# A change to a kernel

A Trainium2 kernel in raw Bass. Each change is traced through the code before it is run; then its result is given, and at the end why.

## The inputs

The reference program's inputs, by name, type and shape:

~~~text
x: float32 [8, 384, 32, 32]
L0_conv_qkvo_w: float32 [1536, 384, 1, 1]
L0_conv_qkvo_b: float32 [1536]
L0_conv_lepe_w: float32 [384, 1, 5, 5]
L0_conv_lepe_b: float32 [384]
L0_conv_proj_w: float32 [384, 384, 1, 1]
L0_conv_proj_b: float32 [384]
L1_conv_x_proj_weight: float32 [4, 44, 384]
L1_conv_dt_projs_weight: float32 [4, 384, 12]
L1_conv_dt_projs_bias: float32 [4, 384]
L1_conv_A_logs: float32 [1536, 16]
L1_conv_Ds: float32 [1536]
L1_conv_ln_weight: float32 [384]
L1_conv_ln_bias: float32 [384]
L2_conv_offset: float32 [48, 2]
L3_conv_wq: float32 [192, 384]
L3_conv_bq: float32 [192]
L3_conv_wk: float32 [192, 384]
L3_conv_bk: float32 [192]
L3_conv_wv: float32 [384, 384]
L3_conv_bv: float32 [384]
L3_conv_w_proj: float32 [384, 384]
L3_conv_b_proj: float32 [384]
L3_conv_bn_gamma: float32 [384]
L3_conv_bn_beta: float32 [384]
L3_conv_bn_mean: float32 [384]
L3_conv_bn_var: float32 [384]
L3_conv_w_se1: float32 [96, 384]
L3_conv_b_se1: float32 [96]
L3_conv_w_se2: float32 [384, 96]
L3_conv_b_se2: float32 [384]
~~~

## The kernel

This version passes the check below. Parts that the changes do not touch are left out, as marked.

~~~python
import numpy as np
import concourse.bass as bass
from concourse import mybir
from contextlib import ExitStack
F32 = mybir.dt.float32
ACT = mybir.ActivationFunctionType
ALU = mybir.AluOpType
AX = mybir.AxisListType
B, C, HH, WW = 8, 384, 32, 32
L = HH * WW
P = 128
NC = C // P
LB = L // P
HALF = 512
HEADS, HD = 12, 32
SC0 = HD ** -0.5
GH = 4
GROUPS0 = HEADS // GH
SB = 2 * LB
TB = 2 * LB * (GH // 2)
K, R, N = 4, 12, 16
XR = R + 2 * N
GN_ = 4
SLOTS = 4
STEPS1 = K * NC * N
HELD = 6
LAG = 3
POS, CPP = 48, 8
PG = POS // 4
QK3 = 192
QC3 = QK3 // 2
SE = C // 4
SC3 = 32.0 ** -0.5
GROUPS = 32
EPS = 1e-5
VEC = {n: i for i, n in enumerate(
    ["bq", "bk", "bv", "bo", "lepe_b", "proj_b", "D0", "D1", "D2", "D3", "ln_w", "ln_b",
     "dtb0", "dtb1", "dtb2", "dtb3", "bv3", "bproj3", "gamma", "beta", "mean", "var", "bse2"])}
NV = len(VEC)
DIRS = [(1, 0), (1, 1), (0, 0), (0, 1)]
DIRS = [(1, 0), (1, 1), (0, 0), (0, 1)]
PER = STEPS1 // K
AHEAD = 1.25
S_STEPS, T_STEPS = 16, 15
def place(i):
    k, u = i // PER, i % PER
    return i, k, u // GN_ % NC, GN_ * (u // (NC * GN_)) + u % GN_
def added_by_vector(run):
    step = GN_ * run + GN_
    at = 66.0
    for g in range(GROUPS0):
        if at - GN_ <= step < at + S_STEPS:
            return False
        at += S_STEPS + T_STEPS + 1.6
    return run >= NC
def slot_used(i):
    k, n = i // N, i % N
    return PER * k + NC * GN_ * (n // GN_) + (NC - 1) * GN_ + n % GN_
def scan_events(first, last):
    out = []
# ... lines 61 to 67 left out
        for kind, lag, late in (("h", 1, 0.91), ("z", LAG, 0.92)):
# ... lines 69 to 79 left out
            out.append((u + 0.42, ("m", 0, run - (2 * per_run - NC))))
    for k in range(1, K + 1):
        ahead = -22 if k < K else -12
        if k == K and last:
            continue
        for hf in range(2):
            out.append((PER * k + ahead + 1.5 * hf + 0.44, ("x", k // K, k % K, hf)))
        out.append((PER * k + ahead + 2.5, ("W", k // K, k % K)))
        out.append((PER * k + ahead + 4.0, ("K", k // K, k % K)))
    for k in range(K + 1):
        for c in range(NC):
            for kind, late, arg in (("d", 0, 2 * c), ("d", 1, 2 * c + 1), ("l", 2, c), ("t", 4, c)):
                u = PER * k - 6 + GN_ * c + late
                if u < 0 or (k == 0 and first) or (k == K and last):
                    continue
                if u < STEPS1:
                    out.append((u + 0.45, (kind, k // K, k % K, arg)))
    for i in range(K * N + SLOTS):
        for kind, late in (("B", 1.0), ("C", 2.3)):
            at = slot_used(i - SLOTS) + late if i >= SLOTS else slot_used(i - SLOTS + K * N) - STEPS1 + late
            if (at < 0) or (i < SLOTS and first) or (i >= K * N and last) or at >= STEPS1:
                continue
            out.append((at, (kind, i // (K * N), i % (K * N))))
    return out
def last_scan_events():
    out = [(0.0, ("h", -1, STEPS1 - 1))]
    out += [(1.0 + u, ("z", -1, STEPS1 - LAG + u)) for u in range(LAG)]
    return out + [(9.0, ("y", -1, STEPS1 // GN_ - 1))]
def first_scan_events():
    out = [(0.0, ("x", 0, 0, 0)), (0.1, ("x", 0, 0, 1)), (0.2, ("W", 0, 0)), (0.25, ("K", 0, 0))]
    out += [(0.3, (kind, 0, i)) for i in range(SLOTS) for kind in "BC"]
    out += [(0.4, ("d", 0, 0, u)) for u in range(2 * NC)]
    out += [(0.5 + 0.1 * c, (kind, 0, 0, c)) for c in range(NC) for kind in "lt"]
    return out + [(0.9, ("a", 0, u)) for u in range(2)]
def norm_events(which, at):
    return [(at, ("ns", which)), (at + 1, ("nm", which)), (at + 2, ("nd", which)), (at + 2.5, ("nv", which)),
            (at + 3.5, ("ne", which)), (at + 4.5, ("nn", which))]
def late_events():
    ev = [(0.5 + 1.6 * q, ("sh", q)) for q in range(6)]
# ... lines 119 to 133 left out
        at = 38.0 + u + (3.0 if u > 4 else 0.0)
# ... lines 135 to 137 left out
    for hf in range(2):
# ... lines 139 to 146 left out
def early_events():
    ev = [(53.0 + 0.6 * c, ("xa", c)) for c in range(NC)] + [(55.0 + 0.8 * j, ("w0", j)) for j in range(3)]
    ev += norm_events("attn0", 55.0)
    ev += [(59.7 + 0.5 * i, ("qk", i)) for i in range(6)] + [(60.3 + 0.5 * i, ("Qk", i)) for i in range(6)]
    ev += [(62.6 + 0.3 * b, ("vt", b)) for b in range(LB)] + [(63.2 + 0.3 * b, ("Vt", b)) for b in range(LB)]
    ev += [(65.9, ("vz",))]
    at = 66.0
    for g in range(GROUPS0):
        for n in range(SB):
            ev += [(at + n * S_STEPS / SB, ("S", SB * g + n)), (at + n * S_STEPS / SB + 0.6, ("R", SB * g + n))]
        at += S_STEPS
        ev += [(at - 0.3, ("N", g)), (at + 0.1, ("M", g))]
        if g:
            ev += [(at - 0.2, ("tv", g - 1)), (at + 0.2, ("pv", g - 1))]
        apart = T_STEPS / TB
        for j in range(TB):
            t = at + 0.3 + apart * j
            ev += [(t, ("T", TB * g + j)), (t + 0.02, ("E", TB * g + j))]
            if j % 2:
                ev += [(t + apart + 0.01, ("V", (TB * g + j) // 2)), (t + 2 * apart + 0.01, ("Z", (TB * g + j) // 2))]
            if j % (TB // 2) == TB // 2 - 1:
                ev += [(t + 2 * apart + 0.2, ("O", 2 * g + j // (TB // 2)))]
        if g:
            ev += [(at + 0.7 + T_STEPS * j / 26, ("dw", g - 1, j)) for j in range(25)]
        at += T_STEPS + 1.6
    ev += [(at - 0.4 + 0.5 * c, ("xb", c)) for c in range(NC)] + [(at + 1.1, ("wg",))]
    ev += [(at, ("tv", NC - 1)), (at + 0.3, ("pv", NC - 1))]
    ev += [(at + 0.8 + 0.2 * j, ("dw", NC - 1, j)) for j in range(25)]
    ev += [(at + 2.9 + 0.5 * c, ("xr", c)) for c in range(NC)]
    ev += [(at + 3.1, ("xn",))]
    ev += [(at + 3.3 + 0.5 * m, ("vo", m)) for m in range(NC)] + [(at + 3.9 + 0.5 * m, ("Vo", m)) for m in range(NC)]
# ... lines 178 to 181 left out
SCAN_KINDS = ("s", "a", "h", "z", "y", "m", "x", "d", "l", "t", "W", "K", "B", "C")
NORM_KINDS = ("ns", "nm", "nd", "nv", "ne", "nn")
EARLY = frozenset(e[0] for _, e in early_events() if e[0] not in NORM_KINDS)
LATE = frozenset(e[0] for _, e in late_events() if e[0] not in NORM_KINDS)
def in_order(*groups):
    return [e for _, e in sorted((pe for g in groups for pe in g), key=lambda pe: pe[0])]
def is_late(ev):
    return ev[0] in LATE or (ev[0] in NORM_KINDS and ev[1] in ("blur", "attn3"))
def is_early(ev):
    return ev[0] in EARLY or (ev[0] in NORM_KINDS and ev[1] in ("attn0", "scan"))
# ... lines 192 to 195 left out
    side, xs, ds = None, None, None if first else (0, 2 * (NC - 1))
    seen = {("x", 0): 2, ("d", 0): 2 * NC if first else 2 * (NC - 1), ("x", 1): 0, ("d", 1): 0}
    out = []
    for ev in order:
        if ev[0] in "xd":
# ... lines 201 to 214 left out
    def __init__(self, handle, per):
        self.h, self.per = handle, per
    def at(self, img, n):
        return img * self.per + (n + 1)
def build(nc, t):
    ctx = ExitStack()
    with ctx:
        def sb(name, cols, parts=P):
            return ctx.enter_context(nc.sbuf_tensor(name, [parts, cols], F32))
        signals = []
        def sem(name, per):
            s = Signal(ctx.enter_context(nc.semaphore(name)), per)
            if per:
                signals.append(s)
            return s
# ... lines 230 to 240 left out
        gnu_t = sb("gnu_t", 40)
        gn0_t = sb("gn0_t", 40)
        ln_t = sb("ln_t", 32)
        se_t = sb("se_t", 64)
        stats = sb("stats", 48)
        stats_ln = sb("stats_ln", 48)
        rinv = sb("rinv", HALF)
        negm = sb("negm", P)
        ones = sb("ones", P)
        mx = sb("mx", 2 * GH * LB)
        own = sb("own_block", LB)
        K1 = 1024
        SIDE = 31 * K1
        R_ = sb("R", SIDE + 18816)
        ps = ctx.enter_context(nc.psum_tensor("ps", [P, 8, HALF], F32))
        ga = group_avg[:, :].rearrange("p (a b m) -> p a b m", a=NC, b=NC)
        def reg(at, words):
            return R_[:, at:at + words]
        def side(at, words):
            return R_[:, SIDE + at:SIDE + at + words]
        def vec(name, c):
            i = VEC[name] * NC + c
            return vecs[:, i:i + 1]
        def banks(b):
            return ps[:, b:b + 2, :].rearrange("p b n -> p (b n)")
        def chunks(a):
            return a.rearrange("p (c l) -> p c l", c=NC)
        def blocks(a):
            return a.rearrange("p (b c) -> p b c", b=LB)
# ... lines 270 to 276 left out
        drive = banks(6)
        xa0 = chunks(side(3072, 3 * K1))
        w0a = chunks(side(12288, NC * 3 * C))
        k4, q4, vT = chunks(side(0, 3 * K1)), chunks(side(6144, 3 * K1)), blocks(side(15744, 3 * K1))
        heads = chunks(side(9216, 3 * K1))
        pT = [side(at, K1).rearrange("p (j q) -> p j q", j=2) for at in (3072, 4096, 5120, 12288)]
        maxrow = side(13312, K1).rearrange("p (b q) -> p b q", b=LB)
        vpad = side(14336, 36 * 36)
        xn0 = chunks(side(6144, 3 * K1))
        wo0, wp0 = chunks(side(3072, NC * C)), chunks(side(3072 + NC * C, NC * C))
        gate0 = [side(12288, K1), side(13312, K1)]
        XA = chunks(side(15744, 3 * K1))
        XC = chunks(side(0, 3 * K1))
# ... lines 290 to 306 left out
        prob3 = [side(4096, K1), side(5120, K1)]
        y3 = chunks(side(6144, 3 * K1))
        wp3, wse1 = chunks(side(9216, NC * C)), chunks(side(9216 + NC * C, NC * SE))
        at3 = SIDE + 9216 + NC * (C + SE)
        wse2 = R_[0:SE, at3:at3 + C]
        wg3 = chunks(side(9216 + NC * (C + SE) + C, NC * C))
        mx4 = mx[:, :].rearrange("p (r b f) -> p r b f", r=GH, b=LB)
        qb = derived[:, 0:3]
        dsum = derived[:, 3:6]
        inv3 = derived[:, 6:9]
        cst3 = derived[:, 9:12]
        qb3 = derived[:, 12:14]
        tmp_d = derived[:, 14:20]
# ... lines 320 to 356 left out
        qk_ps = sem("qk_projected", 6)
        qk_sb = sem("qk_evacuated", 6)
        vt_ps = sem("vT_projected", LB)
        vt_sb = sem("vT_evacuated", LB)
        s_ps = sem("scores_for_max", GROUPS0 * SB)
        s_max = sem("rowmax_ready", GROUPS0 * SB)
        n_sb = sem("negmax_ready", GROUPS0)
        n_ps = sem("negmax_turned", GROUPS0)
        n_row = sem("maxrow_ready", GROUPS0)
        t_ps = sem("scoresT_ready", GROUPS0 * TB)
        t_exp = sem("probsT_ready", GROUPS0 * TB)
        pv_ps = sem("products_done", GROUPS0 * TB // 2)
        o_sb = sem("heads_ready", 2 * GROUPS0)
# ... lines 370 to 445 left out
        def img3(a, img):
            return a[img].rearrange("(c p) l -> p c l", p=P)
        def transposed(ap):
            return ap.rearrange("p (h w) -> p w h", w=WW)
        @block.sync
        def _(sp):
# ... lines 452 to 465 left out
            def scan(img, kind, k, first=False):
# ... lines 467 to 474 left out
                if kind == "B":
# ... lines 476 to 480 left out
                    row = bc_d[i // N, i % N:i % N + 1, :]
                    sp.dma_start(rows_b[i % SLOTS], row.to_broadcast([P, L])).then_inc(b_ld[i % SLOTS].h, 16)
                if kind == "C":
                    i = k
# ... lines 485 to 488 left out
                    row = bc_d[i // N, N + i % N:N + i % N + 1, :]
                    sp.dma_start(rows_c[i % SLOTS], row.to_broadcast([P, L])).then_inc(c_ld[i % SLOTS].h, 16)
            def late(img, kind, c=0, last=False):
                quads = o2_d.rearrange("(q j) (y x) -> q y j x", q=4, x=WW)
# ... lines 493 to 536 left out
            def early(img, kind, c=0, j=0, first=False):
                if kind == "xa":
                    if c == 0 and first:
                        sp.wait_ge(p0_ps.h, p0_ps.at(0, NC))
                    elif c == 0 and first is not None:
                        sp.wait_ge(y3_ps.h, y3_ps.at(img - 2, 2 * NC))
                    sp.dma_start(xa0[:, c, :], img3(t["x"], img)[:, c, :]).then_inc(xa_in.h, 16)
                if kind == "w0":
                    sp.dma_start(w0a[:, :, c * C:(c + 1) * C], t["w_qkvo"][:, :, c * C:(c + 1) * C]).then_inc(wa_in.h, 16)
                if kind == "xb":
                    sp.wait_ge(t_ps.h, t_ps.at(img, GROUPS0 * TB))
                    sp.dma_start(xn0[:, c, :], img3(t["x"], img)[:, c, :]).then_inc(xb_in.h, 16)
                if kind == "wg":
                    sp.wait_ge(pv_ps.h, pv_ps.at(img, GROUPS0 * TB // 2))
                    sp.dma_start(wo0, t["w_qkvo"][:, :, 3 * C:4 * C]).then_inc(wb_in.h, 16)
                    sp.dma_start(wp0, t["w_proj0"]).then_inc(wb_in.h, 16)
# ... lines 553 to 591 left out
        def _(pe):
            def group_mean(src, col):
                for m in range(NC):
                    near = [a for a in range(NC) if abs(a - m) < 2]
                    for a in near:
                        mm = pe.matmul(ps[:, 3, col + m:col + m + 1], ga[:, a, m, :], src[:, a:a + 1],
                                       start=a == near[0], stop=a == near[-1])
                return mm
            def project(dst, lhs, rhs, parts=P):
                for hf in range(2):
                    for c in range(NC):
                        mm = pe.matmul(dst[0:parts, hf * HALF:(hf + 1) * HALF], lhs[:, c], rhs(c, hf),
                                       start=c == 0, stop=c == NC - 1)
                return mm
            def rows_of(x):
                return lambda c, hf: x[:, c, hf * HALF:(hf + 1) * HALF]
            def turn_blocks(bank, src):
                for b in range(LB):
                    mm = pe.matmul(ps[:, bank + b // 4, (b % 4) * P:(b % 4 + 1) * P], src(b), ident[:, :],
                                   start=True, stop=True, is_transpose=True)
                return mm
            def after_inputs(img, xs, ds):
                if xs is not None:
                    pe.wait_ge(xd_sb.h, xd_sb.at(img + xs[0], xs[1]))
                if ds is not None:
                    pe.wait_ge(dt_abs.h, dt_abs.at(img + ds[0], ds[1]))
            def after_side(img, ev):
# ... lines 619 to 634 left out
                    pe.wait_ge(f_sb.h, f_sb.at(img - 1, n))
                if kind == "qk":
                    pe.wait_ge(qk_sb.h, qk_sb.at(img + 1, n))
                if kind == "vt":
                    pe.wait_ge(vt_sb.h, vt_sb.at(img + 1, n))
                if kind == "S":
                    pe.wait_ge(s_max.h, s_max.at(img + 1, n))
                if kind == "N":
                    pe.wait_ge(n_row.h, n_row.at(img + 1, n))
                if kind == "T":
                    pe.wait_ge(t_exp.h, t_exp.at(img + 1, n))
                if kind == "vo":
                    pe.wait_ge(vo_sb.h, vo_sb.at(img + 1, n))
# ... lines 648 to 668 left out
            def early(img, kind, a=0, j=0, scans=1, first=False):
# ... lines 670 to 690 left out
                if kind == "S":
                    g, qc, hf = a // SB, a % SB // 2, a % 2
                    if a == 0:
                        pe.wait_ge(qk_sb.h, qk_sb.at(img, 6))
                        pe.wait_ge(vt_sb.h, vt_sb.at(img, LB))
                    bank = 0 if scans else 4 * (a % 2)
                    if scans and a:
                        pe.wait_ge(s_max.h, s_max.at(img, a))
                    if not scans and a >= 2:
                        pe.wait_ge(s_max.h, s_max.at(img, a - 1))
                    if a % SB == 0 and g:
                        pe.wait_ge(t_exp.h, t_exp.at(img, TB * g))
                        pe.wait_ge(o_sb.h, o_sb.at(img, 2 * g))
                    for r in range(GH):
                        mm = pe.matmul(ps[:, bank + r, :], q4[HD * r:HD * r + HD, g, qc * P:(qc + 1) * P],
                                       k4[HD * r:HD * r + HD, g, hf * HALF:(hf + 1) * HALF], start=True, stop=True)
                    mm.then_inc(s_ps.h, 1)
                if kind == "N":
                    pe.wait_ge(n_sb.h, n_sb.at(img, a + 1))
                    pe.matmul(ps[:, 0, 0:P], negm[:, :], ident[:, :], start=True, stop=True, is_transpose=True)\
                        .then_inc(n_ps.h, 1)
                if kind == "T":
                    g, qh, kb, pair = a // TB, a % TB // (2 * LB), a % (2 * LB) // 2, a % 2
                    bank = 0 if scans else 4 * (a % 2)
                    if a % TB == 0:
                        pe.wait_ge(n_row.h, n_row.at(img, g + 1))
                    if scans and a:
                        pe.wait_ge(t_exp.h, t_exp.at(img, a))
                    if not scans and a >= 2:
                        pe.wait_ge(t_exp.h, t_exp.at(img, a - 1))
                    for j in range(2):
                        row = HD * (2 * pair + j)
                        pe.matmul(ps[:, bank + j, :], k4[row:row + HD, g, kb * P:(kb + 1) * P],
                                  q4[row:row + HD, g, qh * HALF:(qh + 1) * HALF], start=True, stop=False)
                    for j in range(2):
                        row = HD * (2 * pair + j)
                        mm = pe.matmul(ps[:, bank + j, :], ones[row:row + LB, :],
                                       maxrow[row:row + LB, 4 * qh:4 * qh + 4, :], start=False, stop=True)
                    mm.then_inc(t_ps.h, 1)
                if kind == "V":
                    g, qh, kb = a // (2 * LB), a // LB % 2, a % LB
                    if kb == 0 and a:
                        pe.wait_ge(o_sb.h, o_sb.at(img, 2 * g + qh))
                    if a % (2 * LB) == 0 and g:
                        pe.wait_ge(lv_sb.h, lv_sb.at(img, g))
                    pe.wait_ge(t_exp.h, t_exp.at(img, 2 * a + 2))
                    for r in range(GH):
                        pe.matmul(ps[HD * r:HD * r + HD, 2, :], vT[:, kb, P * g + HD * r:P * g + HD * r + HD],
                                  pT[(2 * a + r // 2) % 4][:, r % 2, :], start=kb == 0, stop=kb == LB - 1)
                if kind == "Z":
                    kb = a % LB
                    for r in range(GH):
                        mm = pe.matmul(ps[HD * r:HD * r + HD, 3, :], ones[:, 0:HD], pT[(2 * a + r // 2) % 4][:, r % 2, :],
                                       start=kb == 0, stop=kb == LB - 1)
                    mm.then_inc(pv_ps.h, 1)
                if kind == "tv":
                    m = a
                    if m < NC - 1:
                        pe.wait_ge(n_sb.h, n_sb.at(img, m + 2))
                    else:
                        pe.wait_ge(o_sb.h, o_sb.at(img, 2 * GROUPS0))
                    turn_blocks(2, lambda b: vT[:, b, m * P:(m + 1) * P]).then_inc(lv_ps.h, 1)
                if kind == "vo":
                    m = a
                    if m == 0:
                        pe.wait_ge(t_exp.h, t_exp.at(img, GROUPS0 * TB))
                        pe.wait_ge(g0_again.h, g0_again.at(img, 1))
                        pe.wait_ge(wb_in.h, wb_in.at(img, 32))
# ... lines 759 to 763 left out
                if kind == "p0":
# ... lines 765 to 767 left out
                    if m == 2:
                        pe.wait_ge(x1.h, x1.at(img, 1))
                    project(banks(2 * (m % 2)), wp0[:, :, m * P:(m + 1) * P], rows_of(heads)).then_inc(p0_ps.h, 1)
            wx = w_xproj[:, :].rearrange("p (c k r) -> p c k r", c=NC, k=K)
            def scan(img, kind, k, u=0, first=False):
# ... lines 773 to 967 left out
        def _(act):
            act.wait_ge(c_in.h, 16 * 14)
            act.activation(negA[:, :], negA[:, :], ACT.Exp).then_inc(pre_a.h, 1)
            act.wait_ge(pre_v.h, 1)
            for which, n in enumerate((PG, POS)):
                at = 1024 + which * 8192
                for lo, wide in [(at, n * 32)] + [(at + 2048 + 64 * j, n) for j in range(5)]:
                    act.activation(R_[:, lo:lo + wide], R_[:, lo:lo + wide], ACT.Exp, scale=-2.0).then_inc(pre_a.h, 1)
            act.wait_ge(pre_v.h, 3)
            def early(img, kind, a=0, j=0, scans=1, first=False):
# ... lines 978 to 982 left out
                    if i < 3:
                        act.activation(q4[:, i, :], banks(2 * (i % 2)), ACT.Identity, bias=qb[:, i:i + 1], scale=SC0)\
                            .then_inc(qk_sb.h, 1)
                    else:
                        act.activation(k4[:, i - 3, :], banks(2 * (i % 2)), ACT.Identity, bias=vec("bk", i - 3))\
                            .then_inc(qk_sb.h, 1)
                if kind == "E":
                    bank = 0 if scans else 4 * (a % 2)
                    act.wait_ge(t_ps.h, t_ps.at(img, a + 1))
                    if a >= 4:
                        act.wait_ge(pv_ps.h, pv_ps.at(img, (a - 4) // 2 + 1))
                    act.activation(pT[a % 4].rearrange("p j q -> p (j q)"), banks(bank), ACT.Exp).then_inc(t_exp.h, 1)
                if kind == "pv":
                    m = a
# ... lines 997 to 1003 left out
                if kind == "Vo":
                    m = a
                    act.wait_ge(vo_ps.h, vo_ps.at(img, m + 1))
                    if m == 2:
                        act.wait_ge(r_sb.h, r_sb.at(img, 1))
                    act.activation(gate0[m % 2], banks(2 * (m % 2)), ACT.Identity, bias=vec("bo", m)).then_inc(vo_sb.h, 1)
            def scan(img, kind, k, u=0, first=False):
                if kind in "xdlt":
# ... lines 1012 to 1014 left out
                if kind == "x":
# ... lines 1016 to 1019 left out
                    elif u == 0 and not first:
                        act.wait_ge(bc_st.h, bc_st.at(img - 1, 16 * (K + k - 1)))
                    act.activation(xdbl[at:at + XR, u * HALF:(u + 1) * HALF], ps[0:XR, 0, :], ACT.Copy).then_inc(xd_sb.h, 1)
                if kind == "d":
                    c, hf = u // 2, u % 2
                    part = dtu[:, c, hf * HALF:(hf + 1) * HALF]
                    if k or not first:
                        act.wait_ge(h_sb.h, h_sb.at(img, PER * k - (NC - 1 - c) * GN_))
                    act.wait_ge(dt_ps.h, dt_ps.at(img, 2 * NC * k + u + 1))
                    act.activation(dt[:, c, hf * HALF:(hf + 1) * HALF], ps[:, 0, :], ACT.Relu,
                                   bias=vec(f"dtb{cols + 2 * back}", c))
                    act.activation(part, ps[:, 0, :], ACT.Abs, bias=vec(f"dtb{cols + 2 * back}", c)).then_inc(dt_abs.h, 1)
                    act.drain()
                    act.activation(part, part, ACT.Exp, scale=-1.0)
                if kind == "l":
                    act.drain()
                    act.activation(dtu[:, u, :], dtu[:, u, :], ACT.Ln, bias=1.0).then_inc(dt_ln.h, 1)
                if kind == "y":
                    act.wait_ge(y_ps.h, y_ps.at(img, GN_ * (u + 1)))
                    act.activation(ysum[:, :, (u % NC) * P:(u % NC + 1) * P], banks(4).rearrange("p (b c) -> p b c", b=LB),
                                   ACT.Copy).then_inc(y_sb.h, 1)
                if kind == "a":
                    i, k, c, n = place(u)
# ... lines 1043 to 1047 left out
                    col = (cols + 2 * back) * NC * N + c * N + n
                    act.activation(decay[i % len(decay)], dt[:, c, :], ACT.Exp, scale=negA[:, col:col + 1]).then_inc(a_sb.h, 1)
            def late(img, kind, u=0):
                if kind == "gl":
# ... lines 1052 to 1060 left out
                if kind == "Q3":
                    i = u
                    act.wait_ge(p3_ps.h, p3_ps.at(img, i + 1))
                    if i < 2:
                        act.activation(q3[0:QC3, i, :], banks(2 * (i % 2))[0:QC3, :], ACT.Identity,
                                       bias=qb3[0:QC3, i:i + 1], scale=SC3).then_inc(p3_sb.h, 1)
                    else:
                        act.activation(k3[0:QC3, i - 2, :], banks(2 * (i % 2))[0:QC3, :], ACT.Identity,
                                       bias=vec96[0:QC3, i:i + 1]).then_inc(p3_sb.h, 1)
                if kind == "e3":
                    act.wait_ge(s3_mx.h, s3_mx.at(img, u + 1))
# ... lines 1072 to 1118 left out
        def _(pool):
# ... lines 1120 to 1123 left out
            def norm(img, which):
                if which == "attn0":
                    pool.wait_ge(g0_eps.h, g0_eps.at(img, 1))
                    pool.tensor_tensor(gn0_t[:, 32:35], gn0_t[:, 24:27], half_neg[:, 0:3], ALU.pow).then_inc(g0_rstd.h, 1)
                if which == "scan":
                    pool.wait_ge(gu_eps.h, gu_eps.at(img, 1))
                    pool.tensor_tensor(gnu_t[:, 32:35], gnu_t[:, 24:27], half_neg[:, 0:3], ALU.pow).then_inc(gu_rstd.h, 1)
                if which in ("blur", "attn3"):
                    pool.wait_ge(gn_eps.h, gn_eps.at(img, 1 + (which == "attn3")))
                    pool.tensor_tensor(gn_t[:, 32:35], gn_t[:, 24:27], half_neg[:, 0:3], ALU.pow).then_inc(gn_rstd.h, 1)
            def scan(img, kind, k, u=0, next_drive=True):
                if kind == "t":
# ... lines 1136 to 1139 left out
                    if cols:
                        u_in = transposed(u_in)
                        d_in, d_out = (a.rearrange("p (w h) -> p w h", h=HH) for a in (d_in, d_out))
                    pool.tensor_tensor(d_out, d_in, u_in, ALU.mult).then_inc(dt_sb.h, 1)
                if kind == "h":
                    i, k, c, n = place(k)
# ... lines 1146 to 1149 left out
                    if next_drive:
                        pool.wait_ge(b_sb.h, b_sb.at(img, i + 2))
                    pool.tensor_tensor(state[i % HELD], state[i % HELD], rows_c[slot], ALU.mult).then_inc(hc_sb.h, 1)
            def late(img, kind, u=0):
                if kind == "ln1":
                    pool.wait_ge(ln_st.h, ln_st.at(img, 1))
                    pool.tensor_tensor(ln_t[:, 16:24], ln_t[:, 24:32], half_neg[:, 0:8], ALU.pow).then_inc(ln_r.h, 1)
                if kind == "ne":
                    norm(img, u)
# ... lines 1159 to 1185 left out
                late(B - 1, *ev[0:2])
        @block.vector
        def _(v):
            v.wait_ge(c_in.h, 16 * 14)
            v.memset(shifts, 0.0)
            sidx, yrow = R_[:, 0:1], R_[:, 32:64]
            v.tensor_scalar(own[:, :], yrow[:, 0:LB], sidx, None, ALU.is_equal)
            kinds = []
            for which, (n, off) in enumerate(((PG, R_[:, 64:64 + 2 * PG].rearrange("p (g d) -> p g d", d=2)[:, :, 1]),
                                              (POS, R_[:, 96:96 + 2 * POS].rearrange("p (g d) -> p g d", d=2)[:, :, 0]))):
                at = 1024 + which * 8192
                expo = R_[:, at:at + n * 32].rearrange("p (g y) -> p g y", y=32)
                band = R_[:, at + 4096:at + 4096 + n * 32].rearrange("p (g y) -> p g y", y=32)
                taps = [R_[:, at + 2048 + 64 * j:at + 2048 + 64 * j + n] for j in range(5)]
                rnd, sub, moved, keep, tot = (R_[:, at + 3072 + 64 * j:at + 3072 + 64 * j + n] for j in range(5))
                MAGIC = 12582912.0
# ... lines 1202 to 1228 left out
                kinds.append((n, expo, band, taps, keep, tot))
            ins.then_inc(pre_v.h, 1)
            v.wait_ge(pre_a.h, 1 + 2 * 6)
            for which, (n, expo, band, taps, keep, tot) in enumerate(kinds):
# ... lines 1233 to 1245 left out
                for q in range(4):
                    ins = v.tensor_copy(dst[32 * q:32 * q + 32, :, q, :], expo[32 * q:32 * q + 32, :, :])
            ins.then_inc(pre_v.h, 1)
            v.tensor_scalar(negA[:, :], negA[:, :], -1.0, None, ALU.mult)
            v.tensor_scalar(qb, vecs[:, VEC["bq"] * NC:VEC["bq"] * NC + NC], SC0, None, ALU.mult)
            v.tensor_scalar(qb3[0:QC3, :], vec96[0:QC3, 0:2], SC3, None, ALU.mult)
            def vec3(name):
                return vecs[:, VEC[name] * NC:VEC[name] * NC + NC]
# ... lines 1254 to 1257 left out
            v.tensor_tensor(dsum, dsum, vec3("D3"), ALU.add)
            v.tensor_scalar(tmp_d[:, 0:3], vec3("var"), EPS, None, ALU.add).then_inc(pre_v.h, 1)
            v.wait_ge(pre_g.h, 2)
            v.tensor_tensor(inv3, inv3, vec3("gamma"), ALU.mult)
# ... lines 1262 to 1269 left out
            def channel_stats(src, t):
                for c in range(NC):
                    for hf in range(2):
                        v.bn_stats(stats[:, c * 12 + hf * 6:c * 12 + hf * 6 + 6], src[:, c, hf * HALF:(hf + 1) * HALF])
                v.drain()
                agg = t[:, 6:12].rearrange("p (c s) -> p c s", s=2)
                for c in range(NC):
                    v.bn_aggr(agg[:, c, :], stats[:, c * 12:c * 12 + 12])
                v.drain()
                return v.tensor_copy(t[:, 0:3], agg[:, :, 0])
            def deviation(t):
                v.tensor_copy(t[:, 3:6], ps[:, 3, 0:3])
                v.drain()
                v.tensor_tensor(t[:, 12:15], t[:, 0:3], t[:, 3:6], ALU.subtract)
                v.drain()
                v.tensor_tensor(t[:, 12:15], t[:, 12:15], t[:, 12:15], ALU.mult)
                v.drain()
                return v.tensor_tensor(t[:, 16:19], t[:, 12:15], t[:, 7:12:2], ALU.add)
            def var_eps(t):
                return v.tensor_scalar(t[:, 24:27], ps[:, 3, 8:11], EPS, None, ALU.add)
            def normalize(dst, src, t):
                for c in range(NC):
                    ins = v.tensor_scalar(dst[:, c, :], src[:, c, :], t[:, 3 + c:4 + c], t[:, 32 + c:33 + c],
                                          ALU.subtract, ALU.mult)
                return ins
# ... lines 1295 to 1335 left out
            def ylast_free(img, last=False):
                if last:
                    v.wait_ge(y3_ps.h, y3_ps.at(img - 1, 2 * NC))
                else:
                    v.wait_ge(p0_ps.h, p0_ps.at(img + 1, NC))
            def u_free(img):
                v.wait_ge(dt_sb.h, dt_sb.at(img, K * NC))
                v.wait_ge(xd_sb.h, xd_sb.at(img, 2 * K))
            def early(img, kind, a=0, j=0, scans=1):
                if kind in ("ns", "nd", "ne", "nn"):
                    norm(img, kind, a)
                if kind == "Vt":
                    v.wait_ge(vt_ps.h, vt_ps.at(img, a + 1))
                    v.tensor_copy(vT[:, a, :], ps[:, a % 2, 0:C]).then_inc(vt_sb.h, 1)
                if kind == "vz":
                    v.memset(vpad, 0.0).then_inc(vz_sb.h, 1)
                if kind == "R":
                    g, qc, hf = a // SB, a % SB // 2, a % 2
                    bank = 0 if scans else 4 * (a % 2)
                    v.wait_ge(s_ps.h, s_ps.at(img, a + 1))
                    v.tensor_reduce(mx4[:, :, qc, hf], ps[:, bank:bank + GH, :], AX.X, ALU.max).then_inc(s_max.h, 1)
                if kind == "N":
                    v.wait_ge(s_max.h, s_max.at(img, SB * (a + 1)))
                    v.tensor_reduce(negm[:, :].rearrange("p (r j) -> p r j", r=GH)[:, :, 0:LB], mx4, AX.X, ALU.max, negate=True)\
                        .then_inc(n_sb.h, 1)
                if kind == "M":
                    v.wait_ge(n_ps.h, n_ps.at(img, a + 1))
                    v.tensor_tensor(maxrow, ps[:, 0:1, 0:P].to_broadcast([P, LB, P]),
                                    own[:, :, None].to_broadcast([P, LB, P]), ALU.mult).then_inc(n_row.h, 1)
                if kind == "O":
                    g, qh = a // 2, a % 2
                    v.wait_ge(pv_ps.h, pv_ps.at(img, LB * (a + 1)))
                    v.reciprocal(rinv[:, :], ps[:, 3, :])
                    v.drain()
                    v.tensor_tensor(heads[:, g, qh * HALF:(qh + 1) * HALF], ps[:, 2, :], rinv[:, :], ALU.mult)\
                        .then_inc(o_sb.h, 1)
                if kind == "dw":
                    m = a
                    vp = vpad.rearrange("p (h w) -> p h w", w=36)
                    sum3 = heads[:, m, :].rearrange("p (h w) -> p h w", w=WW)
                    v.drain()
                    if j == 0:
                        v.wait_ge(lv_sb.h, lv_sb.at(img, m + 1))
                    win = vp[:, j // 5:j // 5 + HH, j % 5:j % 5 + WW]
                    ins = v.scalar_tensor_tensor(sum3, win, lepe_w[:, m * 25 + j:m * 25 + j + 1], sum3, ALU.mult, ALU.add)
                    if j == 24:
                        ins.then_inc(lp_sb.h, 1)
                if kind == "xn":
                    v.wait_ge(xb_in.h, xb_in.at(img, 16 * NC))
                    normalize(xn0, xn0, gn0_t).then_inc(g0_again.h, 1)
# ... lines 1386 to 1391 left out
                if kind == "x1":
# ... lines 1393 to 1396 left out
                    v.scalar_tensor_tensor(XA[:, m, :], banks(2 * (m % 2)), vec("proj_b", m), XA[:, m, :],
                                           ALU.add, ALU.add).then_inc(x1.h, 1)
            def scan(img, kind, k, u=0, first=False):
                if kind == "m":
# ... lines 1401 to 1410 left out
                if kind == "y":
# ... lines 1412 to 1415 left out
                    if k >= STEPS1 // GN_ - NC:
                        dst = ylast[:, :, c * P:(c + 1) * P]
                    v.tensor_tensor(dst, banks(4).rearrange("p (b c) -> p b c", b=LB), part, ALU.add).then_inc(y_sb.h, 1)
                if kind == "t":
                    v.wait_ge(dt_ln.h, dt_ln.at(img, k * NC + u + 1))
                    v.tensor_tensor(dt[:, u, :], dt[:, u, :], dtu[:, u, :], ALU.add).then_inc(dt_sum.h, 1)
                if kind == "s":
                    i, k, c, n = place(k)
# ... lines 1424 to 1428 left out
                    if i or not first:
                        v.wait_ge(h_sb.h, h_sb.at(img, i))
                    v.tensor_tensor(drive, dtu[:, c, :], rows_b[slot], ALU.mult).then_inc(b_sb.h, 1)
                    if i >= HELD or not first:
                        v.wait_ge(y_ps.h, y_ps.at(img, i - HELD + 1))
# ... lines 1434 to 1436 left out
                    if DIRS[k][1]:
                        a, b, h = a[:, ::-1], b[:, ::-1], h[:, ::-1]
                    v.tensor_tensor_scan(h, a, b, 0.0, ALU.mult, ALU.add).then_inc(h_sb.h, 1)
            def late(img, kind, u=0):
                agg = ln_t[:, 0:16].rearrange("p (b s) -> p b s", s=2)
                if kind in ("ns", "nd", "ne", "nn"):
                    norm(img, kind, u)
                if kind == "ln1":
# ... lines 1445 to 1451 left out
                    v.drain()
                    v.tensor_scalar(ln_t[:, 24:32], agg[:, :, 1], EPS, None, ALU.add).then_inc(ln_st.h, 1)
                if kind == "ln2":
                    v.wait_ge(ln_r.h, ln_r.at(img, 1))
# ... lines 1456 to 1557 left out
def _chunks(a):
    return np.ascontiguousarray(a.reshape(NC, P, -1).transpose(1, 0, 2).reshape(P, -1))
def kernel(**inputs):
# ... lines 1561 to 1578 left out
    arrays = {
# ... lines 1580 to 1589 left out
        "col_row": np.tile(np.arange(32, dtype=np.float32), (P, 1)),
# ... lines 1591 to 1597 left out
    for name, v in arrays.items():
        feed["in_" + name] = np.ascontiguousarray(v)
        t[name] = nc.dram_tensor("in_" + name, v.shape, F32, kind="ExternalInput").ap()
    t["out"] = nc.dram_tensor("out_0", (B, C, L), F32, kind="ExternalOutput").ap()
    for name, shape in [("bc_scratch", (K, 2 * N, L)), ("shift_scratch", (P, (POS + PG) * P)),
                        ("rows_scratch", (C, L)), ("blur_scratch", (C, L))]:
        t[name] = nc.dram_tensor(name, shape, F32, kind="Internal").ap()
# ... lines 1605 to 1608 left out
~~~

## The check

Each version is built for the chip and then run in the instruction-level simulator with its race detector on. The run must end, and the outputs must be finite and agree with the reference within bounds. A version can fail by a data race, a semaphore race, a deadlock, NaN or inf, wrong values, a read of memory that it has not written, or a refusal by the build. The simulator fills memory that was never written with NaN and refuses most reads of bytes that still belong to an earlier tile. The race detector takes semaphore waits and drains, with what follows from them, as order. Queue order serves between TensorE's matmuls and transposes, except in the row-tile case below; on another engine it does not order a compute instruction's write after an earlier compute instruction's read, whatever the distance. It also counts as data races, when nothing orders them, two engines on one PSUM bank and 32-partition quadrant, reads included; two matmuls from different row tiles of one tiling mode into one bank and quadrant; and two Pool instructions in which different Q7 cores both read or both write the same 16 partitions, the cores being counted from each operand's start partition. A wait on an engine's compute instruction covers its earlier compute instructions. Most reads of SBUF or PSUM bytes last written under another tensor's name are refused, padding included.

## Change 1, to the kernel above

~~~diff
--- before.py
+++ after.py
@@ -41,7 +41,7 @@
 DIRS = [(1, 0), (1, 1), (0, 0), (0, 1)]
 PER = STEPS1 // K
 AHEAD = 1.25
-S_STEPS, T_STEPS = 16, 15
+S_STEPS, N_STEPS, T_STEPS = 16, 3.3, 12
 def place(i):
     k, u = i // PER, i % PER
     return i, k, u // GN_ % NC, GN_ * (u // (NC * GN_)) + u % GN_
@@ -51,7 +51,7 @@
     for g in range(GROUPS0):
         if at - GN_ <= step < at + S_STEPS:
             return False
-        at += S_STEPS + T_STEPS + 1.6
+        at += S_STEPS + N_STEPS + T_STEPS + 1.3
     return run >= NC
 def slot_used(i):
     k, n = i // N, i % N
@@ -154,21 +154,24 @@
     for g in range(GROUPS0):
         for n in range(SB):
             ev += [(at + n * S_STEPS / SB, ("S", SB * g + n)), (at + n * S_STEPS / SB + 0.6, ("R", SB * g + n))]
+            ev += [(at + n * S_STEPS / SB + 0.65, ("P", SB * g + n))]
+        ev += [(at + (3.0 if g == 0 else 0.3), ("q2", g))]
         at += S_STEPS
-        ev += [(at - 0.3, ("N", g)), (at + 0.1, ("M", g))]
+        ev += [(at, ("N1", g)), (at + 0.02, ("N2", g)), (at + 1.0, ("N3", g)), (at + 1.02, ("N4", g)), (at + 2.0, ("N5", g)),
+               (at + 2.05, ("N", g)), (at + 2.6, ("M", g)), (at + 2.7, ("mr", g))]
         if g:
-            ev += [(at - 0.2, ("tv", g - 1)), (at + 0.2, ("pv", g - 1))]
+            ev += [(at + 0.2, ("tv", g - 1)), (at + 0.3, ("pv", g - 1))]
+            ev += [(at + 1.3 + (N_STEPS + T_STEPS - 1.0) * j / 26, ("dw", g - 1, j)) for j in range(25)]
+        at += N_STEPS
         apart = T_STEPS / TB
         for j in range(TB):
             t = at + 0.3 + apart * j
             ev += [(t, ("T", TB * g + j)), (t + 0.02, ("E", TB * g + j))]
             if j % 2:
-                ev += [(t + apart + 0.01, ("V", (TB * g + j) // 2)), (t + 2 * apart + 0.01, ("Z", (TB * g + j) // 2))]
+                ev += [(t + apart + 0.01, ("V", (TB * g + j) // 2))]
             if j % (TB // 2) == TB // 2 - 1:
-                ev += [(t + 2 * apart + 0.2, ("O", 2 * g + j // (TB // 2)))]
-        if g:
-            ev += [(at + 0.7 + T_STEPS * j / 26, ("dw", g - 1, j)) for j in range(25)]
-        at += T_STEPS + 1.6
+                ev += [(t + apart + 0.2, ("O", 2 * g + j // (TB // 2)))]
+        at += T_STEPS + 1.3
     ev += [(at - 0.4 + 0.5 * c, ("xb", c)) for c in range(NC)] + [(at + 1.1, ("wg",))]
     ev += [(at, ("tv", NC - 1)), (at + 0.3, ("pv", NC - 1))]
     ev += [(at + 0.8 + 0.2 * j, ("dw", NC - 1, j)) for j in range(25)]
@@ -244,14 +247,17 @@
         se_t = sb("se_t", 64)
         stats = sb("stats", 48)
         stats_ln = sb("stats_ln", 48)
-        rinv = sb("rinv", HALF)
         negm = sb("negm", P)
         ones = sb("ones", P)
-        mx = sb("mx", 2 * GH * LB)
-        own = sb("own_block", LB)
+        nmx = sb("nmx", 2 * GH * LB)
+        sums = sb("sums", 2 * GH * LB)
+        diff = sb("diff", 2 * GH * LB)
+        nmax = sb("nmax", GH * LB)
+        logs = sb("logs", GH * LB)
+        nrow = sb("nrow", P)
         K1 = 1024
         SIDE = 31 * K1
-        R_ = sb("R", SIDE + 18816)
+        R_ = sb("R", SIDE + 19840)
         ps = ctx.enter_context(nc.psum_tensor("ps", [P, 8, HALF], F32))
         ga = group_avg[:, :].rearrange("p (a b m) -> p a b m", a=NC, b=NC)
         def reg(at, words):
@@ -280,7 +286,8 @@
         k4, q4, vT = chunks(side(0, 3 * K1)), chunks(side(6144, 3 * K1)), blocks(side(15744, 3 * K1))
         heads = chunks(side(9216, 3 * K1))
         pT = [side(at, K1).rearrange("p (j q) -> p j q", j=2) for at in (3072, 4096, 5120, 12288)]
-        maxrow = side(13312, K1).rearrange("p (b q) -> p b q", b=LB)
+        q2 = [[side(at, K1) for at in pair] for pair in ((10240, 11264), (6144, 11264), (6144, 7168))]
+        k2 = [side(13312, K1), side(18816, K1)]
         vpad = side(14336, 36 * 36)
         xn0 = chunks(side(6144, 3 * K1))
         wo0, wp0 = chunks(side(3072, NC * C)), chunks(side(3072 + NC * C, NC * C))
@@ -310,7 +317,8 @@
         at3 = SIDE + 9216 + NC * (C + SE)
         wse2 = R_[0:SE, at3:at3 + C]
         wg3 = chunks(side(9216 + NC * (C + SE) + C, NC * C))
-        mx4 = mx[:, :].rearrange("p (r b f) -> p r b f", r=GH, b=LB)
+        nmx4, sums4, diff4 = (a[:, :].rearrange("p (r b f) -> p r b f", r=GH, b=LB) for a in (nmx, sums, diff))
+        nmax3, logs3 = (a[:, :].rearrange("p (r b) -> p r b", r=GH) for a in (nmax, logs))
         qb = derived[:, 0:3]
         dsum = derived[:, 3:6]
         inv3 = derived[:, 6:9]
@@ -360,6 +368,13 @@
         vt_sb = sem("vT_evacuated", LB)
         s_ps = sem("scores_for_max", GROUPS0 * SB)
         s_max = sem("rowmax_ready", GROUPS0 * SB)
+        s_sum = sem("half_sums_ready", GROUPS0 * SB)
+        n_df = sem("max_differences_ready", GROUPS0)
+        n_ex = sem("max_differences_exp", GROUPS0)
+        n_l = sem("row_sums_ready", GROUPS0)
+        n_ln = sem("row_logs_ready", GROUPS0)
+        q2_in = sem("qk_moved", 16 * (4 + 8 * GROUPS0))
+        mr_in = sem("maxrow_moved", 64 * GROUPS0)
         n_sb = sem("negmax_ready", GROUPS0)
         n_ps = sem("negmax_turned", GROUPS0)
         n_row = sem("maxrow_ready", GROUPS0)
@@ -543,6 +558,25 @@
                     sp.dma_start(xa0[:, c, :], img3(t["x"], img)[:, c, :]).then_inc(xa_in.h, 16)
                 if kind == "w0":
                     sp.dma_start(w0a[:, :, c * C:(c + 1) * C], t["w_qkvo"][:, :, c * C:(c + 1) * C]).then_inc(wa_in.h, 16)
+                if kind == "q2":
+                    g = c
+                    if g == 0:
+                        sp.wait_ge(s_ps.h, s_ps.at(img, 1))
+                        for pair in range(2):
+                            for row in (HD, HD + 64):
+                                sp.dma_start(k2[pair][row:row + 1, :], ones[0:LB, :]).then_inc(q2_in.h, 16)
+                    else:
+                        sp.wait_ge(t_ps.h, t_ps.at(img, TB * g))
+                    for r in range(GH):
+                        rows = slice(64 * (r % 2), 64 * (r % 2) + HD)
+                        sp.dma_start(q2[g][r // 2][rows, :], q4[HD * r:HD * r + HD, g, :]).then_inc(q2_in.h, 16)
+                        sp.dma_start(k2[r // 2][rows, :], k4[HD * r:HD * r + HD, g, :]).then_inc(q2_in.h, 16)
+                if kind == "mr":
+                    g = c
+                    sp.wait_ge(n_row.h, n_row.at(img, g + 1))
+                    for r in range(GH):
+                        row = 64 * (r % 2) + HD
+                        sp.dma_start(q2[g][r // 2][row:row + 1, :], nrow[HD * r:HD * r + LB, :]).then_inc(mr_in.h, 16)
                 if kind == "xb":
                     sp.wait_ge(t_ps.h, t_ps.at(img, GROUPS0 * TB))
                     sp.dma_start(xn0[:, c, :], img3(t["x"], img)[:, c, :]).then_inc(xb_in.h, 16)
@@ -638,7 +672,7 @@
                 if kind == "vt":
                     pe.wait_ge(vt_sb.h, vt_sb.at(img + 1, n))
                 if kind == "S":
-                    pe.wait_ge(s_max.h, s_max.at(img + 1, n))
+                    pe.wait_ge(s_sum.h, s_sum.at(img + 1, n))
                 if kind == "N":
                     pe.wait_ge(n_row.h, n_row.at(img + 1, n))
                 if kind == "T":
@@ -695,9 +729,9 @@
                         pe.wait_ge(vt_sb.h, vt_sb.at(img, LB))
                     bank = 0 if scans else 4 * (a % 2)
                     if scans and a:
-                        pe.wait_ge(s_max.h, s_max.at(img, a))
+                        pe.wait_ge(s_sum.h, s_sum.at(img, a))
                     if not scans and a >= 2:
-                        pe.wait_ge(s_max.h, s_max.at(img, a - 1))
+                        pe.wait_ge(s_sum.h, s_sum.at(img, a - 1))
                     if a % SB == 0 and g:
                         pe.wait_ge(t_exp.h, t_exp.at(img, TB * g))
                         pe.wait_ge(o_sb.h, o_sb.at(img, 2 * g))
@@ -714,18 +748,16 @@
                     bank = 0 if scans else 4 * (a % 2)
                     if a % TB == 0:
                         pe.wait_ge(n_row.h, n_row.at(img, g + 1))
+                        pe.wait_ge(q2_in.h, q2_in.at(img, 16 * (4 + 8 * (g + 1))))
+                        pe.wait_ge(mr_in.h, mr_in.at(img, 64 * (g + 1)))
                     if scans and a:
                         pe.wait_ge(t_exp.h, t_exp.at(img, a))
                     if not scans and a >= 2:
                         pe.wait_ge(t_exp.h, t_exp.at(img, a - 1))
                     for j in range(2):
-                        row = HD * (2 * pair + j)
-                        pe.matmul(ps[:, bank + j, :], k4[row:row + HD, g, kb * P:(kb + 1) * P],
-                                  q4[row:row + HD, g, qh * HALF:(qh + 1) * HALF], start=True, stop=False)
-                    for j in range(2):
-                        row = HD * (2 * pair + j)
-                        mm = pe.matmul(ps[:, bank + j, :], ones[row:row + LB, :],
-                                       maxrow[row:row + LB, 4 * qh:4 * qh + 4, :], start=False, stop=True)
+                        rows = slice(64 * j, 64 * j + HD + 1)
+                        mm = pe.matmul(ps[:, bank + j, :], k2[pair][rows, kb * P:(kb + 1) * P],
+                                       q2[g][pair][rows, qh * HALF:(qh + 1) * HALF], start=True, stop=True)
                     mm.then_inc(t_ps.h, 1)
                 if kind == "V":
                     g, qh, kb = a // (2 * LB), a // LB % 2, a % LB
@@ -735,18 +767,13 @@
                         pe.wait_ge(lv_sb.h, lv_sb.at(img, g))
                     pe.wait_ge(t_exp.h, t_exp.at(img, 2 * a + 2))
                     for r in range(GH):
-                        pe.matmul(ps[HD * r:HD * r + HD, 2, :], vT[:, kb, P * g + HD * r:P * g + HD * r + HD],
-                                  pT[(2 * a + r // 2) % 4][:, r % 2, :], start=kb == 0, stop=kb == LB - 1)
-                if kind == "Z":
-                    kb = a % LB
-                    for r in range(GH):
-                        mm = pe.matmul(ps[HD * r:HD * r + HD, 3, :], ones[:, 0:HD], pT[(2 * a + r // 2) % 4][:, r % 2, :],
-                                       start=kb == 0, stop=kb == LB - 1)
+                        mm = pe.matmul(ps[HD * r:HD * r + HD, 2, :], vT[:, kb, P * g + HD * r:P * g + HD * r + HD],
+                                       pT[(2 * a + r // 2) % 4][:, r % 2, :], start=kb == 0, stop=kb == LB - 1)
                     mm.then_inc(pv_ps.h, 1)
                 if kind == "tv":
                     m = a
                     if m < NC - 1:
-                        pe.wait_ge(n_sb.h, n_sb.at(img, m + 2))
+                        pe.wait_ge(s_sum.h, s_sum.at(img, SB * (m + 2)))
                     else:
                         pe.wait_ge(o_sb.h, o_sb.at(img, 2 * GROUPS0))
                     turn_blocks(2, lambda b: vT[:, b, m * P:(m + 1) * P]).then_inc(lv_ps.h, 1)
@@ -986,6 +1013,24 @@
                     else:
                         act.activation(k4[:, i - 3, :], banks(2 * (i % 2)), ACT.Identity, bias=vec("bk", i - 3))\
                             .then_inc(qk_sb.h, 1)
+                if kind == "P":
+                    g, qc, hf = a // SB, a % SB // 2, a % 2
+                    bank = 0 if scans else 4 * (a % 2)
+                    act.wait_ge(s_max.h, s_max.at(img, a + 1))
+                    for r in range(GH):
+                        ins = act.activation(ps[:, bank + r, :], ps[:, bank + r, :], ACT.Exp, bias=nmx4[:, r, qc, hf:hf + 1],
+                                             accum_out=sums4[:, r, qc, hf:hf + 1])
+                    ins.then_inc(s_sum.h, 1)
+                if kind == "N2":
+                    act.wait_ge(n_df.h, n_df.at(img, a + 1))
+                    act.activation(diff[:, :], diff[:, :], ACT.Exp).then_inc(n_ex.h, 1)
+                if kind == "N4":
+                    act.wait_ge(n_l.h, n_l.at(img, a + 1))
+                    act.activation(logs[:, :], logs[:, :], ACT.Ln).then_inc(n_ln.h, 1)
+                if kind == "O":
+                    g, qh = a // 2, a % 2
+                    act.wait_ge(pv_ps.h, pv_ps.at(img, LB * (a + 1)))
+                    act.activation(heads[:, g, qh * HALF:(qh + 1) * HALF], ps[:, 2, :], ACT.Copy).then_inc(o_sb.h, 1)
                 if kind == "E":
                     bank = 0 if scans else 4 * (a % 2)
                     act.wait_ge(t_ps.h, t_ps.at(img, a + 1))
@@ -1189,7 +1234,6 @@
             v.wait_ge(c_in.h, 16 * 14)
             v.memset(shifts, 0.0)
             sidx, yrow = R_[:, 0:1], R_[:, 32:64]
-            v.tensor_scalar(own[:, :], yrow[:, 0:LB], sidx, None, ALU.is_equal)
             kinds = []
             for which, (n, off) in enumerate(((PG, R_[:, 64:64 + 2 * PG].rearrange("p (g d) -> p g d", d=2)[:, :, 1]),
                                               (POS, R_[:, 96:96 + 2 * POS].rearrange("p (g d) -> p g d", d=2)[:, :, 0]))):
@@ -1353,22 +1397,27 @@
                     g, qc, hf = a // SB, a % SB // 2, a % 2
                     bank = 0 if scans else 4 * (a % 2)
                     v.wait_ge(s_ps.h, s_ps.at(img, a + 1))
-                    v.tensor_reduce(mx4[:, :, qc, hf], ps[:, bank:bank + GH, :], AX.X, ALU.max).then_inc(s_max.h, 1)
-                if kind == "N":
+                    v.tensor_reduce(nmx4[:, :, qc, hf], ps[:, bank:bank + GH, :], AX.X, ALU.max, negate=True)\
+                        .then_inc(s_max.h, 1)
+                if kind == "N1":
                     v.wait_ge(s_max.h, s_max.at(img, SB * (a + 1)))
-                    v.tensor_reduce(negm[:, :].rearrange("p (r j) -> p r j", r=GH)[:, :, 0:LB], mx4, AX.X, ALU.max, negate=True)\
+                    v.tensor_reduce(nmax3, nmx4, AX.X, ALU.min)
+                    v.drain()
+                    v.tensor_tensor(diff4, nmax3[:, :, :, None].to_broadcast([P, GH, LB, 2]), nmx4, ALU.subtract)\
+                        .then_inc(n_df.h, 1)
+                if kind == "N3":
+                    v.wait_ge(s_sum.h, s_sum.at(img, SB * (a + 1)))
+                    v.wait_ge(n_ex.h, n_ex.at(img, a + 1))
+                    v.tensor_tensor(diff[:, :], diff[:, :], sums[:, :], ALU.mult)
+                    v.drain()
+                    v.tensor_reduce(logs3, diff4, AX.X, ALU.add).then_inc(n_l.h, 1)
+                if kind == "N5":
+                    v.wait_ge(n_ln.h, n_ln.at(img, a + 1))
+                    v.tensor_tensor(negm[:, :].rearrange("p (r j) -> p r j", r=GH)[:, :, 0:LB], nmax3, logs3, ALU.subtract)\
                         .then_inc(n_sb.h, 1)
                 if kind == "M":
                     v.wait_ge(n_ps.h, n_ps.at(img, a + 1))
-                    v.tensor_tensor(maxrow, ps[:, 0:1, 0:P].to_broadcast([P, LB, P]),
-                                    own[:, :, None].to_broadcast([P, LB, P]), ALU.mult).then_inc(n_row.h, 1)
-                if kind == "O":
-                    g, qh = a // 2, a % 2
-                    v.wait_ge(pv_ps.h, pv_ps.at(img, LB * (a + 1)))
-                    v.reciprocal(rinv[:, :], ps[:, 3, :])
-                    v.drain()
-                    v.tensor_tensor(heads[:, g, qh * HALF:(qh + 1) * HALF], ps[:, 2, :], rinv[:, :], ALU.mult)\
-                        .then_inc(o_sb.h, 1)
+                    v.tensor_copy(nrow[:, :], ps[:, 0, 0:P]).then_inc(n_row.h, 1)
                 if kind == "dw":
                     m = a
                     vp = vpad.rearrange("p (h w) -> p h w", w=36)
@@ -1376,6 +1425,7 @@
                     v.drain()
                     if j == 0:
                         v.wait_ge(lv_sb.h, lv_sb.at(img, m + 1))
+                        v.wait_ge(o_sb.h, o_sb.at(img, 2 * m + 2))
                     win = vp[:, j // 5:j // 5 + HH, j % 5:j % 5 + WW]
                     ins = v.scalar_tensor_tensor(sum3, win, lepe_w[:, m * 25 + j:m * 25 + j + 1], sum3, ALU.mult, ALU.add)
                     if j == 24:
~~~

### Trace

1. The hunks in order.
- Constants: `N_STEPS` 3.3, `T_STEPS` 12. `added_by_vector` gets the same period, 32.6.
- `early_events`: new kinds P, q2, N1 to N5, mr. Z goes, and dw, tv, pv and O move.
- Buffers: `rinv`, `mx`, `own` go. `nmx`, `sums`, `diff`, `nmax`, `logs`, `nrow` come, and `R_` grows by 1024 words.
- Views: `q2` and `k2` replace `maxrow`.
- Semaphores: `s_sum`, `n_df`, `n_ex`, `n_l`, `n_ln`, `q2_in`, `mr_in`.
- SP: q2 and mr DMAs.
- PE: S and `after_side` wait on `s_sum`; T becomes one 33-row matmul per bank; Z goes and V increments `pv_ps`; tv waits on `s_sum`.
- ACT: P (exp in place in PSUM), N2, N4, O.
- Vector: R negates; N1, N3, N5; M is a copy; O goes; dw waits on `o_sb`.

2. Space. Growth is +4096 for `R_`, −2048 for `rinv`, −288 for `mx` and `own`, and +1536 for the new small tensors: 3296 bytes. The full total cannot be formed from the printed lines, so no refusal is shown.

3. Count convention. `at` returns `img * self.per + (n + 1)`. With counts from zero, the R wait on `s_ps.at(img, a + 1)` would ask for 2 after one S, and the passing code would stop. The signals list must therefore be primed by one in lines left out. New names go through `sem` and join that list.

4. Do `q2` and `k2` overlay live bytes? q4[g] is at 6144+1024g, heads[g] at 9216+1024g.
- g=0 uses 10240 and 11264, that is heads[1] and heads[2], first written as heads in groups 1 and 2.
- g=1 uses 6144 (q4[0], finished) and 11264. g=2 uses 6144 and 7168 (q4[1], finished).
- The writes for g=1 and g=2 wait on `t_ps.at(img, TB * g)`, which is after every S and T of the group before, and T had waited for all its DMAs.
- `k2[0]` spans 13312..14336 and ends where `vpad` begins. `k2[1]` spans 18816..19840, just past vT. At g=0 the wait on `s_ps` covers the earlier PE reads of `w0a`.
No overlap fault is found.

5. Are rows 32 and 96 written before T reads 33 rows? `k2[pair][row:row + 1, :]` takes 8x128 ones, 1024 words. The `q2` rows come from `nrow[HD * r:HD * r + LB, :]` by mr. T waits `q2_in` at 192 for g=0, exactly the 12 DMAs issued, then 320 and 448; `mr_in` at 64, 128, 192. No later DMA on these semaphores is issued before those waits are met, since the next group needs `t_ps`. Operands start at partitions 0 or 64, and the two row tiles write two different banks. These counts and tiles agree.

6. Values. `nmx` is −max per half; `nmax` is the min, thus −max overall. `diff` is max_half − max, its exp times `sums` is added over halves, and N5 gives −max − ln(sum). Exp in E is then normalised, so dropping the division in O is right. N1 and N3 drain between dependent instructions, and their crossings to ACT carry waits. The arithmetic holds.

7. PSUM users. R reads the banks of S, then P waits `s_max.at(img, a + 1)`. The next S waits `s_sum`. tv into banks 2 and 3 waits `s_sum.at(img, SB * (m + 2))`, all P of the group. V waits `lv_sb` and `o_sb`. V's last matmul signals O, and dw waits `o_sb.at(img, 2 * m + 2)`. Each bank handover has a wait.

8. Can the release of bank 0 now depend on an ACT instruction queued behind one that needs bank 0? Previously S was released by `s_max`, raised by Vector. Now `after_side` for S waits `s_sum`, raised by P on ACT. The scan kinds x and d also use bank 0: ACT reads `ps[0:XR, 0, :]` for x and `ps[:, 0, :]` for d.

9. Times in group 0. `at` is 66 and S_STEPS / SB is 16/16 = 1, so S(n) is at 66+n, R at +0.6, P at +0.65. PER is 192/4 = 48. x for k=2 is at 48·2 − 22 + 0.44 = 74.44. S(8) is at 74.00, R(8) at 74.60, P(8) at 74.65. So x sorts between S(8) and P(8).

10. Following the queues at that point.
- PE issues S(8), then x. x must not overwrite bank 0 while S(8) is in use, so its side wait is `s_sum` for nine S.
- ACT reaches x at 74.44 before P at 74.65. Its evacuation needs the x matmul.
- P(8), which raises `s_sum` to the ninth count, is behind that evacuation on ACT.
ACT's queue is strict FIFO, as the Trainium skill's PSUM page states, so a stalled evacuation holds P(8) back. PE waits for P(8), P(8) is behind ACT's x, and ACT's x waits for PE. In the version before, R on Vector broke this circle.

11. Is it a single chance alignment? Group 2 begins at 66+65.2 = 131.2. S is at .2 fractions and P at .85. d for k=3 starts at 48·3 − 6 + 0.45 = 138.45, between S at 138.2 and P at 138.85. The same shape returns with `dt_ps`. E escapes it: T and E are only 0.02 apart, and for instance T at 90.1 and E at 90.12 leave d at 90.45 outside.

12. What is unseen: `bank0_users` in full, the head of `after_side`, the end of the early event function and part of the scan event function, and the engine loops that merge events. The printed `in_order` sorts by time, and the printed `after_side` branch names `s_sum`; a reordering of P ahead of x is not shown.

13. Weighing. Memory overlays, counts, softmax algebra and PSUM handovers close on printed waits. The circle of step 10 does not depend on timing, since it lies in queue order, and it is met in the first image whose scan carries early work. The forecast is a deadlock around S(8), x and P(8); the remaining doubt is the unseen merge code.

Verdict before the run: it deadlocks (chance of passing: 21 in 100).

### Result

The version deadlocked.

~~~text
DeadlockException: Deadlock detected!
simulate(): machine quiescent with 7 timeline(s) still parked — deadlock:
  Core 0: ACT waits for PE, PE waits for ACT.
  The program has branches, so an instruction said to be still to come may never run.
  Core 0: ACT is stuck at I-13764 (EventSemaphore, just before kernel.py:1067): xproj_in_psum (Sem167) is 5 and must be >= 6. PE I-3480 (Matmult, kernel.py:820) would add 1, but comes 3 instructions after I-3477, where PE is stuck; 19 more instructions would add to it.
  Core 0: PE is stuck at I-3477 (EventSemaphore, just before kernel.py:820): half_sums_ready (Sem142) is 57 and must be >= 58. ACT I-13770 (Activation, kernel.py:1021) would add 1, but comes 5 instructions after I-13764, where ACT is stuck; 87 more instructions would add to it.
  Core 0: PL is stuck at I-17864 (TensorTensor, kernel.py:1197): drive_ready (Sem188) is 76 and must be >= 77. DVE I-21177 (TensorTensor, kernel.py:1481) would add 1, but comes 2 instructions after I-21174, where DVE is stuck; 500 more instructions would add to it.
  Core 0: DVE is stuck at I-21174 (TensorReduce, kernel.py:1400): scores_for_max (Sem140) is 58 and must be >= 59. PE I-3495 (Matmult, kernel.py:739) would add 1, but comes 16 instructions after I-3477, where PE is stuck; 86 more instructions would add to it.
  Core 0: SP is stuck at I-403 (DMACopy, kernel.py:485): xproj_evacuated (Sem168) is 5 and must be >= 7. ACT I-13765 (Activation, kernel.py:1067) would add 1, but comes 1 instruction after I-13764, where ACT is stuck; 19 more instructions would add to it.
~~~

## Trying a fix

Step 10 found this. The message's `half_sums_ready` 57 against 58 is P(8) of the second image, held behind ACT's x evacuation, whose `xproj_in_psum` 5 against 6 needs PE's waiting x. P must precede x; because P needs Vector's R, R must move too. Step 11's group 2 clash is mended likewise.

~~~diff
--- before.py
+++ after.py
@@ -154,6 +154,6 @@
     for g in range(GROUPS0):
         for n in range(SB):
-            ev += [(at + n * S_STEPS / SB, ("S", SB * g + n)), (at + n * S_STEPS / SB + 0.6, ("R", SB * g + n))]
-            ev += [(at + n * S_STEPS / SB + 0.65, ("P", SB * g + n))]
+            ev += [(at + n * S_STEPS / SB, ("S", SB * g + n)), (at + n * S_STEPS / SB + 0.02, ("R", SB * g + n))]
+            ev += [(at + n * S_STEPS / SB + 0.04, ("P", SB * g + n))]
         ev += [(at + (3.0 if g == 0 else 0.3), ("q2", g))]
         at += S_STEPS
~~~

S, R and P now sit 0.04 apart, as T and E sit 0.02 apart. The x events at .44 and .94 and d at .45 miss the windows at .0, .6 and .2, so PE, Vector and ACT meet them in one order. Counts and space are unchanged. Risks are a left-out scan event between S and P on which one of them depends, and a race or wrong value that the deadlock hid. Chance of passing: 77 in 100.

The patched version passed the check.

The run confirms that deadlock and race check both pass with `R` at +0.02 and `P` at +0.04; the patched version was not run on a chip. The patch cures the fault: `P` now precedes `x` and `d` on ACT. It gives up most of the 0.6 of a step after `S` in which other Vector and ACT work could sort ahead of `R` and `P`. No run moved `P` alone, so the need to move `R` too is not proven.

## Why change 1 failed

The rule comes from the code: an engine meets its waits in queue order, so the instruction that releases a bank must not stand behind one that needs the bank's next result. In the passing kernel `s_max` was raised by `R` on Vector. The evacuations of `x` and `d` are on ACT, so they could not stand ahead of it in its queue. A chip would hang too, since both queues hold waits that only the other's later instructions meet.

The trace in hindsight. The forecast was right, and by the real cause. Steps 8 to 10 decided it: the message's 58 is exactly the "nine S" of step 10 (48 + 9 + 1), and its 6 is the fifth `x`.

Step 3's priming rested on left-out lines; the values 57 and 5 fit it. The exact side wait before `x` in step 10 and the merge order in step 12 were also unseen; the message bears out both at the place where the run stopped.

Step 11's second place, `d` at 138.45 between 138.2 and 138.85, was not reached, because the run stopped earlier. In the patched version that `P` lies at 138.24, ahead of `d`.

To carry over. When the release of a shared buffer, here a PSUM bank, moves to another engine, check that in that engine's queue the releasing instruction and the buffer's other users stand in the order in which the producer fills the buffer, for each group's offset.
